# A change to a kernel

A Trainium2 kernel in raw Bass. Each change is traced through the code before it is run; then its result is given, and at the end why.

## The inputs

The reference program's inputs, by name, type and shape:

~~~text
x: float32 [4, 512, 512]
ctx_2048: float32 [4, 512, 512]
mask_BxS2_bk0: bool [4, 512]
L0_attn_q_w: float32 [512, 512]
L0_attn_q_b: float32 [512]
L0_attn_kv_w: float32 [1024, 512]
L0_attn_kv_b: float32 [1024]
L0_attn_o_w: float32 [512, 512]
L0_xattn_gamma: float32 []
L0_ffn_w_gate: float32 [2048, 512]
L0_ffn_w_up: float32 [2048, 512]
L0_ffn_w_down: float32 [512, 2048]
L1_attn_Wqkv: float32 [512, 1536]
L1_attn_bqkv: float32 [1536]
L1_attn_Wo: float32 [512, 512]
L1_attn_bo: float32 [512]
L1_ffn_gate_up_packed: int32 [2816, 64]
L1_ffn_gate_up_scales: float16 [4, 2816]
L1_ffn_down_packed: int32 [512, 176]
L1_ffn_down_scales: float16 [11, 512]
~~~

## The kernel

This version passes the check below. Parts that the changes do not touch are left out, as marked.

~~~python
from contextlib import ExitStack
import concourse.bass as bass
import numpy as np
from concourse import mybir
F32 = mybir.dt.float32
F32R = mybir.dt.float32r
BF16 = mybir.dt.bfloat16
F16 = mybir.dt.float16
I32 = mybir.dt.int32
U32 = mybir.dt.uint32
U8 = mybir.dt.uint8
U16 = mybir.dt.uint16
# ... lines 13 to 15 left out
P = 128
B, S, D = 4, 512, 512
NT = S // P
NF = D // P
# ... lines 20 to 23 left out
class Memory:
    def __init__(self, nc, tiles, names, stage):
        self.nc, self.tiles, self.names, self.stage, self.sems = nc, tiles, names, stage, []
    def sbuf(self, name, shape, dt=F32, side="left"):
        return self.tiles.enter_context(self.nc.sbuf_tensor(f"{self.stage}_{name}", shape, dt, side=side))
    def sem(self, name):
        self.sems.append(self.names.enter_context(self.nc.semaphore(f"{self.stage}_{name}")))
        return self.sems[-1]
class Past:
    def __init__(self, norm, names, sems):
# ... lines 34 to 41 stand in the diff
    def __init__(self, nc, ctx, n):
        self.stats = ctx.enter_context(nc.sbuf_tensor(f"norm{n}_stats", [P, NT, 6], F32))
        self.mean_var = ctx.enter_context(nc.sbuf_tensor(f"norm{n}_mean_var", [P, NT, 2], F32))
        self.var = ctx.enter_context(nc.sbuf_tensor(f"norm{n}_var_eps", [P, NT], F32))
        self.rstd = ctx.enter_context(nc.sbuf_tensor(f"norm{n}_rstd", [P, NT], F32))
        self.power = ctx.enter_context(nc.sbuf_tensor(f"norm{n}_power", [P, NT], F32))
def transpose_tiles(pe, bank, source, ident, tiles=4):
# ... lines 49 to 51 left out
def split_matmuls(pe, bank, lhs, rhs, tiles, before=None):
# ... lines 53 to 58 left out
def wait_apart(eng, past, *waits):
    eng.wait_ge(past, 1)
    for sem, value in waits:
# ... lines 62 to 64 left out
def wait_tile(eng, sem, b, t, per=1, k=None):
# ... lines 66 to 75 left out
class Norm:
    def __init__(self, m, X, tiles):
        self.X, self.stats, self.mean_var = X, tiles.stats, tiles.mean_var
        self.var, self.rstd, self.power = tiles.var, tiles.rstd, tiles.power
        self.power_set, self.summed, self.measured, self.averaged, self.var_ready, self.rstd_ready, self.normed = (
            m.sem(n) for n in ("power_set", "summed", "measured", "averaged", "var_ready", "rstd_ready", "normed"))
    def constants(self, dve):
        dve.memset(self.power[:], -0.5).then_inc(self.power_set, 1)
    def statistics(self, dve, b, t):
        wait_apart(dve, self.power_set, (self.summed, b * NT + t + 1))
        dve.bn_stats(self.stats[:, t, :], self.X[:, b, t, :]).then_inc(self.measured, 1)
        wait_apart(dve, self.power_set, (self.measured, b * NT + t + 1))
        dve.bn_aggr(self.mean_var[:, t, :], self.stats[:, t, :]).then_inc(self.averaged, 1)
    def variance(self, dve, b):
        dve.wait_ge(self.averaged, (b + 1) * NT)
        dve.tensor_scalar(self.var[:], self.mean_var[:, :, 1], LN_EPS, None, ALU.add).then_inc(self.var_ready, 1)
    def scale(self, dve, b, tiles=range(NT)):
        for t in tiles:
            dve.wait_ge(self.rstd_ready, b + 1)
            dve.tensor_scalar(self.X[:, b, t, :], self.X[:, b, t, :], self.mean_var[:, t, 0:1], self.rstd[:, t:t + 1],
                              ALU.subtract, ALU.mult).then_inc(self.normed, 1)
    def root(self, pool, b):
        pool.wait_ge(self.var_ready, b + 1)
        pool.tensor_tensor(self.rstd[:], self.var[:], self.power[:], ALU.pow).then_inc(self.rstd_ready, 1)
class TileNorm:
    def __init__(self, m, X, tiles):
        self.X, self.stats, self.mean_var = X, tiles.stats, tiles.mean_var
        self.var, self.rstd, self.power = tiles.var, tiles.rstd, tiles.power
        self.power_set, self.summed, self.measured, self.averaged, self.var_ready, self.rstd_ready, self.normed = (
            m.sem(n) for n in ("power_set", "summed", "measured", "averaged", "var_ready", "rstd_ready", "normed"))
# ... lines 106 to 109 left out
    def statistics(self, dve, b, t):
        if not there(b, t):
            return
        i = t % NT
        wait_apart(dve, self.power_set, (self.summed, b * NT + t + 1))
        dve.bn_stats(self.stats[:, i, :], self.tile(b, t)).then_inc(self.measured, 1)
        wait_apart(dve, self.power_set, (self.measured, b * NT + t + 1))
        dve.bn_aggr(self.mean_var[:, i, :], self.stats[:, i, :]).then_inc(self.averaged, 1)
        wait_tile(dve, self.averaged, b, t)
        dve.tensor_scalar(self.var[:, i:i + 1], self.mean_var[:, i, 1:2], LN_EPS, None,
                          ALU.add).then_inc(self.var_ready, 1)
    def root(self, pool, b, t):
        if not there(b, t):
            return
        i = t % NT
        wait_tile(pool, self.var_ready, b, t)
        pool.tensor_tensor(self.rstd[:, i:i + 1], self.var[:, i:i + 1], self.power[:, 0:1], ALU.pow).then_inc(self.rstd_ready, 1)
    def scale(self, dve, b, t):
        if not there(b, t):
            return
        i = t % NT
        wait_tile(dve, self.rstd_ready, b, t)
        dve.tensor_scalar(self.tile(b, t), self.tile(b, t), self.mean_var[:, i, 0:1], self.rstd[:, i:i + 1],
# ... lines 133 to 143 stand in the diff
        v_column = m.sbuf("v_column", [P, NF])
# ... lines 145 to 151 stand in the diff
        qkT = m.sbuf("qkT", [P, 2, NQ, S], F32R)
        v = m.sbuf("v", [P, 2, NT, D], F32R)
        probs = m.sbuf("probs", [P, NT, S])
        pT = m.sbuf("pT", [P, 2, NT, S], F32R)
# ... lines 156 to 158 left out
        norm = Norm(m, X, norm_tiles)
# ... lines 160 to 171 left out
        place = {group: n for n, group in enumerate(order)}
# ... lines 173 to 182 left out
        qk_ready, qk_rotated, qk_summed, qk_high, qk_low = (
            m.sem(n) for n in ("qk_ready", "qk_rotated", "qk_summed", "qk_high", "qk_low"))
        v_ready, v_biased, v_high, v_low = (m.sem(n) for n in ("v_ready", "v_biased", "v_high", "v_low"))
        scores_ready, neg_ready, probs_ready, p_turned, p_high, p_low = (
            m.sem(n) for n in ("scores_ready", "neg_ready", "probs_ready", "p_turned", "p_high", "p_low"))
# ... lines 188 to 195 left out
        def _(sp):
            for f in range(NF):
                sp.dma_start(x_raw[0][:, f], rows(xT_in[0])[:, f]).then_inc(xt_loaded[f], 16)
# ... lines 199 to 201 left out
            for c in range(NF):
                sp.dma_start(columns(w_raw[1], c), columns(rows(qk_wT[1]), c)).then_inc(k_loaded[c], 16)
            sp.dma_start(v_raw, rows(v_w)).then_inc(v_loaded, 16)
            sp.dma_start(o_raw, rows(o_wT)).then_inc(o_loaded, 16)
            def x_in_place(b):
                sp.dma_start(X[:, b], rows(x_in[b])).then_inc(x_loaded[b], 16)
            sp.wait_ge(w_low, NQ)
            for f in range(NF):
                sp.dma_start(xt[:, f], rows(xT_in[1])[:, f]).then_inc(xt_loaded[f], 16)
# ... lines 211 to 214 left out
            x_in_place(1)
            x_in_place(2)
            for b in range(2, B):
# ... lines 218 to 223 stand in the diff
                pool.wait_ge(qk_rotated, b * NQ + o + 1)
                if b * NQ + o >= 2:
                    pool.wait_ge(qk_high, b * NQ + o - 1)
                    pool.wait_ge(qk_low, b * NQ + o - 1)
# ... lines 228 to 230 left out
            def low(b, o):
                pool.wait_ge(qk_high, b * NQ + o + 1)
                pool.tensor_tensor(qkT[:, 1, o], qk[:, o % 2], qkT[:, 0, o].bitcast(F32), ALU.subtract).then_inc(qk_low, 1)
            for b in range(B):
                for o in range(NQ):
                    add(b, o)
                    if o >= 1:
                        low(b, o - 1)
# ... lines 239 to 245 stand in the diff
                act.dma_start(columns(w_raw[0], c), columns(rows(qk_wT[0]), c)).then_inc(q_loaded[c], 16)
            def x_highs(b):
                for f in range(NF):
# ... lines 249 to 251 left out
                    act.activation(xT[:, 0, f], x_raw[b][:, f], ACT.Copy).then_inc(x_high, 1)
# ... lines 253 to 256 left out
            def qk_highs(b, o):
                act.wait_ge(qk_summed, b * NQ + o + 1)
                if b and o == 0:
                    act.wait_ge(scores_ready, b * NT)
# ... lines 261 to 296 left out
        def _(dve):
# ... lines 298 to 307 left out
            def rotate(b, o):
# ... lines 309 to 314 left out
                for half in range(2):
                    to = slice(64 * half, 64 * half + 64)
                    at = slice(64 - 64 * half, 128 - 64 * half)
# ... lines 318 to 327 left out
            for b in range(B):
# ... lines 329 to 351 left out
                for t in range(NT):
                    dve.wait_ge(scores_ready, b * NT + t + 1)
# ... lines 354 to 367 left out
                dve.wait_ge(x_loaded[b], 16)
                for t in range(NT):
# ... lines 370 to 379 stand in the diff
                n = place[group]
                if n >= 4:
                    pe.wait_ge(*freed(*order[n - 4]))
                return bank(*group)[:]
            def project(b, o):
                w, c = divmod(o, NF)
# ... lines 386 to 389 left out
                split_matmuls(pe, take("qk", b, o), lambda a, k: wT[:, a, k, w, c * P:(c + 1) * P],
                              lambda a, k: xT[:, a, k], NF).then_inc(qk_ready, 1)
            def turn(b, t):
# ... lines 393 to 395 left out
                transpose_tiles(pe, banks[t], probs[:, t].rearrange("p (s n) -> p s n", s=NT), ident).then_inc(p_turned, 1)
# ... lines 397 to 400 left out
            for e in range(NF):
                to = take("fold", 0, e)
# ... lines 403 to 406 left out
            to = take("bias", 0, 0)
# ... lines 408 to 411 left out
            for b in range(B):
# ... lines 413 to 419 left out
                for t in range(NT):
                    split_matmuls(pe, take("scores", b, t), lambda a, k: qkT[:, a, k, t * P:(t + 1) * P],
                                  lambda a, k: qkT[:, a, NF + k], NF).then_inc(scores_ready, 1)
# ... lines 423 to 435 left out
        return Past(norm, names, m.sems)
class TernaryWeights:
    FF = 4 * D
    CHUNK = FF
# ... lines 440 to 452 stand in the diff
        raw = [self.raw[n // 4][:, n % 4] for n in range(8)]
        self.chunks = raw + [raw[n] for n in (2, 3, 6, 7)]
        halves = [raw[n].bitcast(BF16)[:, h * self.CHUNK:(h + 1) * self.CHUNK] for n in (0, 1, 4, 5) for h in range(2)]
        self.homes = [self.first[:]] + halves[:7]
    def load(self, sp, n, sources):
        w, c = divmod(n, 4)
        columns = rows(sources[w])[:, :, c * D:(c + 1) * D] if w < 2 else rows(sources[w])[:, 4 * c:4 * c + 4]
        sp.dma_start(self.chunks[n].rearrange("p (k n) -> p k n", k=4), columns).then_inc(self.loaded[n], 16)
    def sum(self, act, n, half, junk=None):
        w, c = divmod(n, 4)
        junk = self.first[:].bitcast(F32) if junk is None else junk
        act.wait_ge(self.loaded[n], 16)
        act.wait_ge(self.summed, 2 * n + half)
        act.activation(junk, self.chunks[n][:, half * 1024:half * 1024 + 1024], ACT.Abs,
                       accum_out=self.sums[:, w, 2 * c + half:2 * c + half + 1]).then_inc(self.summed, 1)
    def total(self, dve, of, n):
        dve.wait_ge(self.summed, 8 * of.stop)
        dve.tensor_reduce(self.sums2[:, of], self.sums[:, of], AX, ALU.add).then_inc(self.totals, 1)
    def means(self, dve, of, bank, n):
        dve.wait_ge(self.spread, n)
        dve.tensor_scalar(self.mean[:, of], bank, 1.0 / float(self.FF * D), self.EPS, ALU.mult, ALU.max).then_inc(self.measured, 1)
        dve.wait_ge(self.measured, n)
        dve.reciprocal(self.rate[:, of], self.mean[:, of]).then_inc(self.rated, 1)
    def shift(self, dve, n):
        dve.wait_ge(self.rated, n // 8 + 1)
        dve.tensor_scalar(self.chunks[n], self.chunks[n], self.rate[:, n // 4:n // 4 + 1], ROUND, ALU.mult,
# ... lines 479 to 481 left out
        dve.tensor_scalar(self.chunks[n], self.chunks[n], ROUND + 1, ROUND - 1, ALU.min, ALU.max).then_inc(self.clipped, 1)
    def keep(self, act, n, home=None):
# ... lines 484 to 508 stand in the diff
        neg = m.sbuf("neg", [P, 2, TILES])
        total = m.sbuf("total", [P, 2, TILES])
        inverse = m.sbuf("inverse", [P, 2, TILES])
        spread = m.sbuf("spread", [P, 2, D])
        part = m.sbuf("part", [P, 2, D])
# ... lines 514 to 522 stand in the diff
        inverted, o_ready, spread_ready, spread_kept, scaled = (
            m.sem(n) for n in ("inverted", "o_ready", "spread_ready", "spread_kept", "scaled"))
        def kept(n):
            g, k = divmod(n, TILES)
# ... lines 527 to 530 left out
        def turned_tile(n):
            g, k = divmod(n, TILES)
            h, q = divmod(k, NF)
            return (pT[:, g % 2, h, :, q * P:(q + 1) * P], banks[3 + n % 2][:].rearrange("p (l q) -> p l q", l=NF))
        @block.sync
        def _(sp):
            past.over(sp)
            sp.dma_start(gamma[:], gamma_in.to_broadcast([P, 1])).then_inc(gamma_loaded, 16)
# ... lines 539 to 551 stand in the diff
                    sp.dma_start(cT[:, b % 2], rows(ctxT_in[b])).then_inc(cT_loaded[b % 2], 16)
                if FIRST_LOAD <= g < FIRST_LOAD + 8:
                    weights.load(sp, g - FIRST_LOAD, w_ternary)
            for n in (8, 9):
                sp.wait_ge(weights.kept, n - 5)
                weights.load(sp, n, w_ternary)
        @block.gpsimd
        def _(pool):
            past.over(pool)
# ... lines 561 to 593 stand in the diff
        @block.scalar
        def _(act):
            past.over(act)
            for n in range(ALL + TILES + 1):
                g, k = divmod(n, TILES)
# ... lines 599 to 605 left out
                if 0 <= t < ALL and t % TILES in BY_ACT:
# ... lines 607 to 609 left out
                    to, source = turned_tile(t)
                    act.activation(to, source, ACT.Copy).then_inc(kept_by_act, 1)
# ... lines 612 to 617 left out
                if k in (3, 5) and FIRST_SUM <= g < FIRST_SUM + 8:
                    weights.sum(act, g - FIRST_SUM, (3, 5).index(k))
                if (g, k) in KEEP_AT:
                    weights.keep(act, KEEP_AT.index((g, k)))
        @block.vector
        def _(dve):
            past.over(dve)
            norm.constants(dve)
            dve.wait_ge(gamma_loaded, 16)
# ... lines 627 to 632 stand in the diff
                t = n - LAG
                if 0 <= t < ALL and t % TILES not in BY_ACT:
                    dve.wait_ge(p_turned, t + 1)
                    if t // TILES >= 2:
                        dve.wait_ge(o_ready, t // TILES - 1)
                    to, source = turned_tile(t)
                    dve.tensor_copy(to, source).then_inc(kept_by_dve, 1)
                if k == 2 and 1 <= g <= PAIRS:
# ... lines 641 to 645 left out
                if k == 1 and 2 <= g <= PAIRS + 1:
# ... lines 647 to 651 left out
                    dve.tensor_tensor(part[:, j % 2], banks[5 + j % 2][:], spread[:, j % 2], ALU.mult).then_inc(scaled, 1)
                if k == 3 and 2 <= g <= PAIRS + 1:
                    norm.statistics(dve, 0, g - 2)
                if k == 4 and 3 <= g <= PAIRS + 2:
                    norm.scale(dve, 0, g - 3)
                if g == MEANS - 1 and k == 6:
                    weights.total(dve, slice(0, 2), 1)
                if g == MEANS and k == 5:
                    weights.means(dve, slice(0, 2), banks[7][:, 0:2], 1)
                if (g, k) in SHIFT_AT:
                    weights.shift(dve, SHIFT_AT.index((g, k)))
                if (g, k) in CLIP_AT:
# ... lines 664 to 676 stand in the diff
                        last = pe.matmul(banks[n % 3][:], xS[:, g % 2, h, q * P:(q + 1) * P], part_of_c[:, g % 2, h],
                                         start=c == 0, stop=c == 1)
                    last.then_inc(scores_ready, 1)
                if g == MEANS and k == 3:
# ... lines 681 to 683 left out
                    pe.matmul(banks[7][:, 0:2], weights.ones[:], weights.sums2[:, 0:2], start=True,
                              stop=True).then_inc(weights.spread, 1)
                t = n - LAG
                if 0 <= t < ALL:
# ... lines 688 to 693 stand in the diff
                    j, f0 = g - 1, k - 4
                    b, pair = divmod(j, NT)
                    if f0 == 0:
# ... lines 697 to 701 left out
                    for f in (f0, f0 + 1):
                        for hh in range(NH):
                            at = slice(DH * hh, DH * hh + DH)
                            last = pe.matmul(banks[5 + j % 2][at, :], cT[:, b % 2, f, pair * P + DH * hh:pair * P + DH * hh + DH],
                                             pT[:, j % 2, hh, f], start=f == 0, stop=f == NF - 1)
                    if f0 == 2:
                        last.then_inc(o_ready, 1)
                        pe.wait_ge(gamma_ready, 1)
# ... lines 710 to 714 left out
                        for qq in range(NF):
                            for hh in range(NH):
                                at = slice(DH * hh, DH * hh + DH)
# ... lines 718 to 721 left out
def ternary_ffn(nc, block, names, past, w_ternary, weights, hadamard, X, norm_tiles, banks, ident):
    FF = 4 * D
    NA = FF // P
    CH = FF // D
    TILES = B * NT
# ... lines 727 to 729 left out
    with ExitStack() as ctx:
# ... lines 731 to 739 left out
        rate = m.sbuf("rate", [P, NT])
# ... lines 741 to 753 left out
        norm = TileNorm(m, X, norm_tiles)
# ... lines 755 to 781 left out
        place = {use: n for n, use in enumerate(order)}
# ... lines 783 to 807 left out
        def _(act):
            past.over(act)
            SUM_AT = ((0, 2), (0, 3), (1, 0), (1, 1), (1, 2), (1, 3), (2, 0), (2, 1))
            def silus(t, c):
# ... lines 812 to 819 left out
                if (t, c) in SUM_AT:
                    n, half = divmod(SUM_AT.index((t, c)), 2)
# ... lines 822 to 967 left out
        def _(pe):
# ... lines 969 to 988 left out
            def step(t):
                gate_up(t, 0)
                gate_up(t, 1)
                if tile(t - 3):
                    pe.wait_ge(yq_ready, t - 2)
                    for g in range(2):
                        to = take("yT", t - 3, g).bitcast(BF16)
# ... lines 996 to 998 left out
                if tile(t - 2):
                    pe.wait_ge(butterfly, 3 * (t - 1))
                    for g in range(CH):
                        to = take("zT", t - 2, g)
# ... lines 1003 to 1010 left out
                if tile(t - 2):
                    for c in range(CH):
                        pe.wait_ge(zT_ready, CH * (t - 2) + c + 1)
                        to = take("y", t - 2, c)
# ... lines 1015 to 1018 left out
                if tile(t + 1):
                    n = t + 1
                    pe.wait_ge(q_ready, n + 1)
                    to = take("qT", n, 0).bitcast(BF16)
# ... lines 1023 to 1041 left out
def causal_attention(nc, block, names, past, gpsimd_copies, wqkv, qk_bias, v_bias, wo, bo_row, later, own_head, X, norm_tiles, banks, ident):
    DH, GH = 32, 4
    GROUPS = B * NF
    STEPS = 11
    SCALE = DH ** -0.5
    MASKED = -10000.0
    TILE = (3, 3, 3, 3, 2, 2, 2, 2, 1, 1, 0)
    FIRST = (0, 1, 2, 3, 0, 1, 2, 3, 0, 2, 0)
    HEADS = (1, 1, 1, 1, 1, 1, 1, 1, 2, 2, 4)
# ... lines 1051 to 1054 left out
    BY_ACT = (1, 3, 4, 5, 7, 8, 9)
# ... lines 1056 to 1064 left out
    with ExitStack() as ctx:
# ... lines 1066 to 1075 left out
        xT = m.sbuf("xT", [P, 2, NF, S], F32R)
# ... lines 1077 to 1093 left out
        norm = Norm(m, X, norm_tiles)
# ... lines 1095 to 1107 left out
        qk_ready, qk_high, qk_low, v_ready, v_kept, sums_ready, tails_kept = (
            m.sem(n) for n in ("qk_ready", "qk_high", "qk_low", "v_ready", "v_kept", "sums_ready", "tails_kept"))
        q_stacked, k_stacked = ([m.sem(f"{x}_stacked_by_sync"), by_gpsimd] for x, by_gpsimd in zip("qk", gpsimd_copies))
        scores_ready, masked, tops_ready, neg_ready, probs_ready, p_turned, kept_by_act, kept_by_dve = (
            m.sem(n) for n in ("scores_ready", "masked", "tops_ready", "neg_ready", "probs_ready", "p_turned",
                               "kept_by_act", "kept_by_dve"))
# ... lines 1114 to 1121 left out
        def raw(n):
            at = (pT[:].rearrange("p r h t -> p (r h t)"), oT[:].rearrange("p f s -> p (f s)"),
# ... lines 1124 to 1134 left out
        def unit_kept(n):
            G, u = divmod(n, NU)
            first = sum(one in BY_ACT for one in range(u))
# ... lines 1138 to 1140 left out
        def tile(n):
            G, k = divmod(n, STEPS)
            i, h, heads = TILE[k], FIRST[k], HEADS[k]
# ... lines 1144 to 1146 left out
        def stack(eng, G, j, by):
            to, stacked = ((qS, q_stacked), (kS, k_stacked))[j]
            eng.wait_ge(qk_low, 2 * G + j + 1)
            if G >= 2 and j == 0:
                eng.wait_ge(scores_ready, (G - 1) * STEPS)
            for c, part in enumerate(PARTS[j]):
                for h in (2 * by, 2 * by + 1):
                    eng.dma_start(to[DH * c:DH * c + DH, G % 2, h].bitcast(F32),
                                  qk[DH * h:DH * h + DH, j, part].bitcast(F32)).then_inc(stacked[by], 16)
        @block.sync
        def _(sp):
            past.over(sp)
            sp.dma_start(bias[:], qk_bias).then_inc(bias_loaded, 16)
            for n, (w, c) in enumerate(pieces):
                if n == 4:
                    stack(sp, 0, 0, 0)
                    stack(sp, 0, 1, 0)
                sp.dma_start(raw(n), piece(rows(wqkv), w, c)).then_inc(w_loaded[n], 16)
            sp.dma_start(w_o[:], rows(wo)).then_inc(wo_loaded, 16)
            for to, source in ((v_column[:], v_bias), (bo, bo_row.to_broadcast([P, D])),
                               (step_in[:], later[:, :, 0:LATER]), (own, own_head[0:LATER])):
                sp.dma_start(to, source).then_inc(consts, 16)
# ... lines 1169 to 1174 stand in the diff
            pool.memset(lowest[:], MASKED).then_inc(masks, 1)
            for i in range(NT):
                pool.memset(count[:, i * GH:(i + 1) * GH], float(P * (NT - 1 - i))).then_inc(masks, 1)
# ... lines 1178 to 1182 left out
            pool.wait_ge(masks, 4 + NT)
            pool.tensor_copy(mask[:], wT[:, 0:P]).then_inc(masks, 1)
            stack(pool, 0, 0, 1)
# ... lines 1186 to 1193 stand in the diff
                    stack(pool, G, 0, 1)
                    stack(pool, G, 1, 1)
                if g == 2:
# ... lines 1197 to 1200 left out
            norm.root(pool, B - 1)
        @block.scalar
        def _(act):
# ... lines 1204 to 1206 left out
            def x_highs(b, f, bank):
                act.wait_ge(x_turned, b * NF + f + 1)
                act.activation(xT[:, 0, f], banks[bank][:], ACT.Copy).then_inc(x_high, 1)
            def high(G, j):
                act.wait_ge(qk_ready, 2 * G + j + 1)
# ... lines 1212 to 1240 left out
            def exps(n):
                G = n // STEPS
                view, i, h, heads, columns = tile(n)
# ... lines 1244 to 1248 left out
                for one in range(heads):
                    at = columns.start + one
# ... lines 1251 to 1285 left out
        def _(dve):
# ... lines 1287 to 1315 left out
            def tops(n):
                G, k = divmod(n, STEPS)
                view, i, h, heads, columns = tile(n)
# ... lines 1319 to 1413 left out
        def _(pe):
# ... lines 1415 to 1424 left out
            def project(G, j, n):
                at = slice(j * D + G % NF * P, j * D + (G % NF + 1) * P)
# ... lines 1427 to 1459 left out
            def score(n):
                G, k = divmod(n, STEPS)
                view, i, h, heads, _ = tile(n)
# ... lines 1463 to 1578 left out
GU = 1408
NI = GU // P
class Fp4Weights:
    UNPACK = 2.0 ** 14
    NG = 4
    ROOM = 3
    def __init__(self, nc, ctx, names):
        GW = 2 * P
        m = self.m = Memory(nc, ctx, names, "fp4_weights")
        self.values = m.sbuf("values", [P, self.NG, NI, GW], F32R)
        self.raw = m.sbuf("raw", [P, self.NG, self.ROOM, GW], U16)
        self.bits = m.sbuf("bits", [P, 2, self.NG, GW], U16)
        self.size = m.sbuf("size", [P, self.NG, GW], U16)
        self.shift = m.sbuf("shift", [P, 1], I32)
        self.scales16 = m.sbuf("scales16", [P, self.NG * NI * 2], F16)
        self.scales = m.sbuf("scales", [P, self.NG, NI, 2])
        self.x_sorted = m.sbuf("x_sorted", [P, NT, D])
        self.loaded = [m.sem(f"loaded_{slot}") for slot in range(self.ROOM)]
        self.scales_loaded, self.scaled, self.shifts_set, self.fields, self.packed, self.unpacked, self.sorted_x = (
            m.sem(n) for n in ("scales_loaded", "scaled", "shifts_set", "fields", "packed", "unpacked", "sorted_x"))
    def load(self, sp, i, gu_packed):
        words = gu_packed.rearrange("(g j) i c -> j g i c", g=self.NG)
        if i >= self.ROOM:
            sp.wait_ge(self.packed, i - self.ROOM + 1)
        for nibble in range(4):
            sp.dma_start(self.raw[32 * nibble:32 * nibble + 32, :, i % self.ROOM],
                         words[:, :, i]).then_inc(self.loaded[i % self.ROOM], 16)
# ... lines 1606 to 1613 left out
    def cut(self, dve, i):
# ... lines 1615 to 1618 left out
        bits, raw, size = (a.bitcast(U32) for a in (self.bits[:, i % 2], self.raw[:, :, i % self.ROOM], self.size[:]))
# ... lines 1620 to 1632 left out
def memory_attention(nc, block, names, past, ctx_in, ctxT_in, mask_in, weights, fp4_in, X, norm_tiles, banks, ident):
    SCALE = D ** -0.5
    DROPPED = 2.0 ** 105
    TILES = B * NT
# ... lines 1637 to 1641 left out
    with ExitStack() as stack:
        m = Memory(nc, stack, names, "memory")
        raw_turned = m.sbuf("raw_turned", [P, NF, S])
        raw = m.sbuf("raw", [P, NT, D])
# ... lines 1646 to 1651 left out
        xT = m.sbuf("xT", [P, 2, 2, NF, P], F32R)
# ... lines 1653 to 1660 left out
        norm = TileNorm(m, X, norm_tiles)
# ... lines 1662 to 1667 left out
        scores_ready, tops_ready, neg_ready, probs_ready, p_turned, p_high, p_low = (
            m.sem(n) for n in ("scores_ready", "tops_ready", "neg_ready", "probs_ready", "p_turned", "p_high", "p_low"))
# ... lines 1670 to 1676 left out
        def _(sp):
            past.over(sp)
            gu_packed, gu_scales = fp4_in
            def key_piece(b, k):
                sp.wait_ge(key_low, max(NF * (b - 1) + k + 1, 0))
                sp.dma_start(raw_turned[:, k], rows(ctxT_in[b])[:, k]).then_inc(key_loaded[k], 16)
            def value_piece(b, k):
                sp.wait_ge(value_low, max(NT * (b - 1) + k + 1, 0))
                sp.dma_start(raw[:, k], rows(ctx_in[b])[:, k]).then_inc(value_loaded[k], 16)
            def load_mask(b):
                sp.wait_ge(drop_ready, b)
                sp.dma_start(mask[:], mask_in[b].to_broadcast([P, S])).then_inc(mask_loaded, 16)
# ... lines 1689 to 1697 left out
            for i in range(weights.ROOM):
                weights.load(sp, i, gu_packed)
            for k in range(NT):
# ... lines 1701 to 1706 stand in the diff
                if t == 0 and b + 1 < B:
                    load_mask(b + 1)
                    for k in range(NT):
                        value_piece(b + 1, k)
                for i in range(weights.ROOM, NI):
                    if CUT_AT[i - weights.ROOM] + 1 == s:
                        weights.load(sp, i, gu_packed)
        @block.gpsimd
        def _(pool):
            past.over(pool)
            def make_drop(b):
# ... lines 1718 to 1721 left out
                pool.tensor_scalar(drop[:, b % 2], mask[:], DROPPED, -DROPPED, ALU.mult, ALU.add).then_inc(drop_ready, 1)
            def low(b, k):
                pool.wait_ge(value_high, NT * b + k + 1)
                pool.tensor_tensor(values[:, b % 2, 1, k], raw[:, k], values[:, b % 2, 0, k].bitcast(F32),
                                   ALU.subtract).then_inc(value_low, 1)
            pool.wait_ge(norm.power_set, 1)
            make_drop(0)
            for k in range(NT):
# ... lines 1730 to 1737 stand in the diff
                for piece in next_pieces(s, VALUES_AT):
                    low(*piece)
        @block.scalar
        def _(act):
            past.over(act)
            def x_highs(s):
                act.wait_ge(x_turned, s + 1)
                if s >= 2:
                    act.wait_ge(scores_ready, s - 1)
                act.activation(xT[:, s % 2, 0], tiles(banks[s % 2]), ACT.Copy).then_inc(x_high, 1)
# ... lines 1748 to 1752 left out
            def key(b, k):
                act.wait_ge(key_loaded[k], 16 * (b + 1))
                if b >= 2:
                    act.wait_ge(scores_ready, NT * (b - 1))
# ... lines 1757 to 1910 left out
def fp4_ffn(nc, block, names, past, weights, d_packed, d_scales, out, X, norm_tiles, banks, ident):
    UNPACK = 2.0 ** 14
    RMS_EPS = 1e-6
    NG = 4
    STEPS = B * NI
    SLOTS = 3
    ENDS = [(b, range(NT)) for b in range(B - 1)] + [(B - 1, range(0, 2)), (B - 1, range(2, NT))]
    with ExitStack() as stack:
# ... lines 1919 to 1925 left out
        xT = m.sbuf("xT", [P, 2, NG, S], F32R)
# ... lines 1927 to 1933 left out
        norm = Norm(m, X, norm_tiles)
# ... lines 1935 to 1949 left out
        def scale(n, g, half):
            return scales[:, g, n % NI, half:half + 1]
        def columns(end):
            b, tiles = end
            return slice(tiles.start, tiles.stop)
        @block.sync
        def _(sp):
# ... lines 1957 to 1962 stand in the diff
                    sp.dma_start(rows(out[b])[:, t], X[:, b, t, :]).then_inc(stored, 16)
            sp.wait_ge(stored, 16 * B * NT)
        @block.gpsimd
        def _(pool):
            past.over(pool)
            def low(n):
                pool.wait_ge(h_high, n + 1)
                pool.tensor_tensor(hT[:, n % SLOTS, 1], up[:, n % 2], hT[:, n % SLOTS, 0].bitcast(F32),
                                   ALU.subtract).then_inc(h_low, 1)
            def invert(k):
                pool.wait_ge(meaned, k + 1)
                at = columns(ENDS[k])
                pool.tensor_tensor(inverse[:, at], mean_square[:, at], norm.power[:, at], ALU.pow).then_inc(rooted, 1)
            def root(k):
                pool.wait_ge(norm.var_ready, k + 1)
                at = columns(ENDS[k])
                pool.tensor_tensor(norm.rstd[:, at], norm.var[:, at], norm.power[:, at], ALU.pow).then_inc(norm.rstd_ready, 1)
# ... lines 1980 to 1987 stand in the diff
                pool.tensor_tensor(gate[:, n % 2, 0], gate[:, n % 2, 0], gate[:, n % 2, 1], ALU.add).then_inc(gate_summed, 1)
                if n:
# ... lines 1990 to 1994 left out
                pool.tensor_tensor(up[:, n % 2], up[:, n % 2], gate[:, n % 2, 0], ALU.mult).then_inc(h_ready, 1)
# ... lines 1996 to 2001 left out
        def _(act):
# ... lines 2003 to 2008 left out
            def first(n):
# ... lines 2010 to 2058 left out
        def _(dve):
            past.over(dve)
            norm.constants(dve)
            def d_cut(i):
                slot, parts = source(i)
# ... lines 2064 to 2104 left out
            def mean(k):
                b, tiles = ENDS[k]
                dve.wait_ge(squared, b * NT + tiles.stop)
                at = columns(ENDS[k])
# ... lines 2109 to 2115 left out
            def variance(k):
                b, tiles = ENDS[k]
                dve.wait_ge(norm.averaged, b * NT + tiles.stop)
                at = columns(ENDS[k])
                dve.tensor_scalar(norm.var[:, at], norm.mean_var[:, at, 1], LN_EPS, None, ALU.add).then_inc(norm.var_ready, 1)
# ... lines 2121 to 2165 left out
        def _(pe):
# ... lines 2167 to 2180 left out
            def sums(n, g, half, ready):
# ... lines 2182 to 2239 left out
def decoder_kernel(nc, ins, out):
    with ExitStack() as ctx:
        X = ctx.enter_context(nc.sbuf_tensor("X", [P, B, NT, D], F32))
        eye = ctx.enter_context(nc.sbuf_tensor("eye", [P, P], F32))
        norm_tiles = [NormTiles(nc, ctx, n) for n in range(2)]
        banks = [ctx.enter_context(nc.psum_tensor(f"bank{n}", [P, 512], F32)) for n in range(8)]
        ident = eye[:]
        eye_ready = ctx.enter_context(nc.semaphore("eye_ready"))
        gpsimd_copies = [ctx.enter_context(nc.semaphore(f"{x}_stacked_by_gpsimd")) for x in "qk"]
        with nc.Block() as block:
# ... lines 2250 to 2256 left out
            @block.tensor
            def _(pe):
                pe.wait_ge(eye_ready, 2)
# ... lines 2260 to 2273 stand in the diff
            causal = causal_attention(nc, block, names(), ternary, gpsimd_copies, i["wqkv"], i["causal_bias"], i["causal_v_bias"], i["wo"], i["bo"],
                                      i["later"], i["own_head"], X, norm_tiles[1], banks, ident)
            ternary.names.close()
            weight_names.close()
            with ExitStack() as shared:
                weights = Fp4Weights(nc, shared, names())
                fp4_in = (i["gu_packed"], i["gu_scales"])
                memory = memory_attention(nc, block, names(), causal, i["ctx"], i["ctxT"], i["mask"], weights, fp4_in, X, norm_tiles[0], banks, ident)
# ... lines 2282 to 2284 left out
        with nc.Block() as block:
            @block.gpsimd
            def _(pool):
                for sem in [eye_ready] + gpsimd_copies + weights.m.sems + fp4.sems:
                    pool.sem_clear(sem)
def rope_tables():
    half = P // 2
    inv_freq = (np.float32(1.0) / np.float32(10000.0) ** (np.arange(half, dtype=np.float32) / np.float32(half)))
    angles = np.arange(S, dtype=np.float32)[None, :] * inv_freq.astype(np.float32)[:, None]
    cos, sin = np.cos(angles).astype(np.float32), np.sin(angles).astype(np.float32)
# ... lines 2295 to 2307 left out
def lay_out(a):
    cos, sin = (np.stack([t * np.float32(P ** -0.5), t], axis=1) for t in rope_tables())
    later, own_head = causal_tables()
    ca = np.ascontiguousarray
    qk_bias = np.concatenate([a["L0_attn_q_b"], a["L0_attn_kv_b"][:D]]).reshape(2 * NF, P)
# ... lines 2313 to 2348 left out
~~~

## The check

Each version is built for the chip and then run in the instruction-level simulator with its race detector on. The run must end, and the outputs must be finite and agree with the reference within bounds. A version can fail by a data race, a semaphore race, a deadlock, NaN or inf, wrong values, a read of memory that it has not written, or a refusal by the build. The simulator fills memory that was never written with NaN and refuses most reads of bytes that still belong to an earlier tile.

## Change 1, to the kernel above

~~~diff
--- before.py
+++ after.py
@@ -34,8 +34,8 @@
         self.norm, self.names, self.sems = norm, names, sems
     def over(self, eng):
         eng.wait_ge(self.norm.summed, B * NT)
-    def clear(self, eng, variance):
-        eng.wait_ge(variance, 1)
+    def clear(self, eng, variance, n=1):
+        eng.wait_ge(variance, n)
         for sem in self.sems:
             eng.sem_clear(sem)
 class NormTiles:
@@ -133,11 +133,12 @@
                           ALU.subtract, ALU.mult).then_inc(self.normed, 1)
 def rows(ap):
     return ap.rearrange("(t p) n -> p t n", p=P)
-def rope_attention(nc, block, names, x_in, xT_in, qk_wT, v_w, o_wT, qk_bias, qk_bias_turned, v_bias, cos, sin, X, norm_tiles, banks, ident):
+def rope_attention(nc, block, names, pairs, x_in, xT_in, qk_wT, v_w, o_wT, qk_bias, qk_bias_turned, v_bias, cos, sin, X, norm_tiles, banks, ident):
     NQ = 2 * NF
     with ExitStack() as ctx:
         m = Memory(nc, ctx, names, "rope")
         wT = m.sbuf("wT", [P, 2, NF, 2, D], F32R)
+        xt = m.sbuf("xt", [P, NF, S])
         fold = m.sbuf("fold", [P, 2, NF, D], F32R)
         bias = m.sbuf("bias", [P, NQ])
         bias_turned = m.sbuf("bias_turned", [P, NQ])
@@ -145,7 +146,6 @@
         fold_bias = m.sbuf("fold_bias", [P, D])
         cosT = m.sbuf("cosT", [P, 2, S])
         sinT = m.sbuf("sinT", [P, 2, S])
-        xt = m.sbuf("xt", [P, NF, S])
         xT = m.sbuf("xT", [P, 2, NF, S], F32R)
         rot = m.sbuf("rot", [P, 2, 2, S])
         qk = m.sbuf("qk", [P, 2, S])
@@ -218,6 +218,10 @@
                 sp.wait_ge(x_low, b * NF)
                 for f in range(NF):
                     sp.dma_start(xt[:, f], rows(xT_in[b])[:, f]).then_inc(xt_loaded[f], 16)
+            sp.wait_ge(norm.normed, NT)
+            sp.wait_ge(qk_ready, B * NQ)
+            pairs.load(sp, 0)
+            pairs.load(sp, 1)
         @block.gpsimd
         def _(pool):
             def add(b, o):
@@ -239,7 +243,8 @@
                     if b and o == 5:
                         norm.root(pool, b - 1)
                 low(b, NQ - 1)
-            norm.root(pool, B - 1)
+            pairs.stack(pool, 0)
+            pairs.stack(pool, 1)
         @block.scalar
         def _(act):
             for c in range(NF):
@@ -370,10 +375,6 @@
                     dve.wait_ge(out_ready, b * NT + t + 1)
                     dve.scalar_tensor_tensor(out=X[:, b, t, :], in0=bank("out", b, t)[:], scalar=inverse[:, t:t + 1],
                                              in1=X[:, b, t, :], op0=ALU.mult, op1=ALU.add).then_inc(norm.summed, 1)
-            for t in range(NT):
-                norm.statistics(dve, B - 1, t)
-            norm.variance(dve, B - 1)
-            norm.scale(dve, B - 1)
         @block.tensor
         def _(pe):
             def take(*group):
@@ -440,13 +441,13 @@
     EPS = 1e-5
     def __init__(self, nc, ctx, names):
         m = self.m = Memory(nc, ctx, names, "weights")
-        self.raw = [m.sbuf(f"raw{w}", [P, 4, self.CHUNK]) for w in range(2)]
-        self.first = m.sbuf("first", [P, self.CHUNK], BF16)
-        self.sums = m.sbuf("sums", [P, 3, 8])
-        self.sums2 = m.sbuf("sums2", [P, 3])
-        self.mean = m.sbuf("mean", [P, 3])
-        self.rate = m.sbuf("rate", [P, 3])
-        self.ones = m.sbuf("ones", [P, P])
+        self.raw = [m.sbuf(f"raw{w}", [P, 4, self.CHUNK], side="right") for w in range(2)]
+        self.first = m.sbuf("first", [P, self.CHUNK], BF16, side="right")
+        self.sums = m.sbuf("sums", [P, 3, 8], side="right")
+        self.sums2 = m.sbuf("sums2", [P, 3], side="right")
+        self.mean = m.sbuf("mean", [P, 3], side="right")
+        self.rate = m.sbuf("rate", [P, 3], side="right")
+        self.ones = m.sbuf("ones", [P, P], side="right")
         self.loaded = [m.sem(f"loaded_{n}") for n in range(12)]
         self.ones_set, self.summed, self.totals, self.spread, self.measured, self.rated, self.shifted, self.clipped, self.kept = (
             m.sem(n) for n in ("ones_set", "summed", "totals", "spread", "measured", "rated", "shifted", "clipped", "kept"))
@@ -484,25 +485,60 @@
         act.wait_ge(self.clipped, n + 1)
         act.wait_ge(self.kept, n)
         act.activation(self.homes[n] if home is None else home, self.chunks[n], ACT.Copy, bias=-ROUND).then_inc(self.kept, 1)
-def head_attention(nc, block, names, past, ctx_in, ctxT_in, gamma_in, w_ternary, weights, X, norm_tiles, banks, ident):
+class HeadPairs:
+    SCALE = 64 ** -0.5
+    def __init__(self, nc, names, ctx_in, X):
+        m = self.m = Memory(nc, None, names, "pairs")
+        self.ctx_in, self.X = ctx_in, X
+        self.start = -(-nc.sbuf_base // 32) * 32
+        def place(name, n, dt):
+            return nc.alloc_sbuf_tensor_at(f"pairs_{name}", [P, 2, 2, D], dt, offset=self.start + n * 4 * 4 * D)
+        self.xd, self.cd = place("xd", 0, F32), place("cd", 1, F32)
+        self.xS, self.cH, self.cL = place("xS", 2, F32R), place("cH", 3, F32R), place("cL", 4, F32R)
+        self.loaded = [m.sem(f"loaded_{slot}") for slot in range(2)]
+        self.scaled_x, self.high_c, self.high_x, self.low_c, self.stacked = (
+            m.sem(n) for n in ("scaled_x", "high_c", "high_x", "low_c", "stacked"))
+    def room(self, m):
+        return m.sbuf("pairs", [P, 5, 2, 2, D])
+    def load(self, sp, g):
+        b, pair = divmod(g, NT)
+        for half in range(2):
+            for h in range(2):
+                to, at = slice(64 * half, 64 * half + 64), slice(64 * h, 64 * h + 64)
+                sp.dma_start(self.xd[to, g % 2, h], self.X[at, b, pair, :]).then_inc(self.loaded[g % 2], 16)
+                sp.dma_start(self.cd[to, g % 2, h],
+                             self.ctx_in[b, pair * P + 64 * h:pair * P + 64 * h + 64]).then_inc(self.loaded[g % 2], 16)
+    def stack(self, pool, g):
+        xd, cd, xS, cH, cL = (tile[:, g % 2] for tile in (self.xd, self.cd, self.xS, self.cH, self.cL))
+        pool.wait_ge(self.loaded[g % 2], 128 * (g // 2 + 1))
+        pool.tensor_scalar(cH, cd, 1.0, 1.0, ALU.mult, ALU.mult).then_inc(self.high_c, 1)
+        pool.tensor_scalar(xd, xd, self.SCALE, 1.0, ALU.mult, ALU.mult).then_inc(self.scaled_x, 1)
+        pool.wait_ge(self.scaled_x, g + 1)
+        pool.tensor_scalar(xS, xd, 1.0, 1.0, ALU.mult, ALU.mult).then_inc(self.high_x, 1)
+        pool.wait_ge(self.high_c, g + 1)
+        pool.tensor_tensor(cL, cd, cH.bitcast(F32), ALU.subtract).then_inc(self.low_c, 1)
+        pool.wait_ge(self.high_x, g + 1)
+        pool.wait_ge(self.low_c, g + 1)
+        pool.tensor_tensor(xS[64:P], xd[64:P], xS[64:P].bitcast(F32), ALU.subtract).then_inc(self.stacked, 1)
+        pool.wait_ge(self.stacked, g + 1)
+def head_attention(nc, block, names, past, pairs, ctxT_in, gamma_in, w_ternary, weights, X, norm_tiles, banks, ident):
     DH, NH = 64, 2
     TILES = NH * NF
     PAIRS = B * NT
     ALL = PAIRS * TILES
-    SCALE = DH ** -0.5
     LAG = 3
     BY_ACT = (1, 3, 4, 6, 7)
     FIRST_LOAD, FIRST_SUM, MEANS = 1, 3, 13
+    PAST_STATISTICS_AT = ((0, 3), (0, 5), (0, 7), (1, 0))
+    PAST_SCALE_AT = ((3, 0), (3, 2), (3, 5), (3, 7))
+    CLEAR_AT = PAIRS - NT + 1
     SHIFT_AT = ((14, 2), (14, 7), (15, 6), (16, 2))
     CLIP_AT = ((14, 6), (15, 2), (15, 7), (16, 6))
     KEEP_AT = ((15, 5), (16, 1), (16, 3), (16, 6))
     with ExitStack() as ctx:
         m = Memory(nc, ctx, names, "heads")
-        xd = m.sbuf("xd", [P, 2, NH, D])
-        cd = m.sbuf("cd", [P, 2, NH, D])
-        xS = m.sbuf("xS", [P, 2, NH, D], F32R)
-        cH = m.sbuf("cH", [P, 2, NH, D], F32R)
-        cL = m.sbuf("cL", [P, 2, NH, D], F32R)
+        pairs.room(m)
+        xS, cH, cL = pairs.xS, pairs.cH, pairs.cL
         cT = m.sbuf("cT", [P, 2, NF, S])
         probs = m.sbuf("probs", [P, 4, D])
         pT = m.sbuf("pT", [P, 2, NH, NF, D])
@@ -514,9 +550,7 @@
         gamma = m.sbuf("gamma", [P, 1])
         gamma_eye = m.sbuf("gamma_eye", [P, P])
         norm = TileNorm(m, X, norm_tiles)
-        gamma_loaded, gamma_ready, scaled_x, high_c, high_x, low_c, stacked = (
-            m.sem(n) for n in ("gamma_loaded", "gamma_ready", "scaled_x", "high_c", "high_x", "low_c", "stacked"))
-        loaded = [m.sem(f"loaded_{slot}") for slot in range(2)]
+        gamma_loaded, gamma_ready = m.sem("gamma_loaded"), m.sem("gamma_ready")
         cT_loaded = [m.sem(f"cT_loaded_{slot}") for slot in range(2)]
         scores_ready, neg_ready, probs_ready, p_turned, kept_by_act, kept_by_dve = (
             m.sem(n) for n in ("scores_ready", "neg_ready", "probs_ready", "p_turned", "kept_by_act", "kept_by_dve"))
@@ -539,13 +573,12 @@
             for g in range(PAIRS):
                 b, pair = divmod(g, NT)
                 if g >= 2:
-                    sp.wait_ge(stacked, g - 1)
-                for half in range(2):
-                    for h in range(NH):
-                        to, at = slice(64 * half, 64 * half + 64), slice(64 * h, 64 * h + 64)
-                        sp.dma_start(xd[to, g % 2, h], X[at, b, pair, :]).then_inc(loaded[g % 2], 16)
-                        sp.dma_start(cd[to, g % 2, h],
-                                     ctx_in[b, pair * P + 64 * h:pair * P + 64 * h + 64]).then_inc(loaded[g % 2], 16)
+                    sp.wait_ge(pairs.stacked, g - 1)
+                    if g == PAIRS - NT:
+                        sp.wait_ge(past.norm.normed, B * NT)
+                    pairs.load(sp, g)
+                if g == CLEAR_AT:
+                    past.clear(sp, norm.var_ready, 3)
                 if pair == 1:
                     if b >= 2:
                         sp.wait_ge(o_ready, (b - 1) * NT)
@@ -561,33 +594,18 @@
             pool.memset(weights.ones[:], 1.0).then_inc(weights.ones_set, 1)
             pool.wait_ge(norm.power_set, 1)
             def stack(g):
-                slot = g % 2
-                pool.wait_ge(loaded[slot], 128 * (g // 2 + 1))
-                if g >= 2:
-                    pool.wait_ge(scores_ready, (g - 1) * TILES)
-                pool.tensor_scalar(cH[:, slot], cd[:, slot], 1.0, 1.0, ALU.mult, ALU.mult).then_inc(high_c, 1)
-                pool.tensor_scalar(xd[:, slot], xd[:, slot], SCALE, 1.0, ALU.mult, ALU.mult).then_inc(scaled_x, 1)
-                pool.wait_ge(scaled_x, g + 1)
-                pool.tensor_scalar(xS[:, slot], xd[:, slot], 1.0, 1.0, ALU.mult, ALU.mult).then_inc(high_x, 1)
-                pool.wait_ge(high_c, g + 1)
-                pool.tensor_tensor(cL[:, slot], cd[:, slot], cH[:, slot].bitcast(F32), ALU.subtract).then_inc(low_c, 1)
-                pool.wait_ge(high_x, g + 1)
-                pool.wait_ge(low_c, g + 1)
-                pool.tensor_tensor(xS[64:P, slot], xd[64:P, slot], xS[64:P, slot].bitcast(F32),
-                                   ALU.subtract).then_inc(stacked, 1)
-                pool.wait_ge(stacked, g + 1)
+                pool.wait_ge(scores_ready, (g - 1) * TILES)
+                pairs.stack(pool, g)
             def add(g):
                 b, pair = divmod(g, NT)
                 pool.wait_ge(scaled, g + 1)
                 pool.tensor_tensor(X[:, b, pair, :], part[:, g % 2], X[:, b, pair, :], ALU.add).then_inc(norm.summed, 1)
-            stack(0)
-            stack(1)
             for g in range(PAIRS):
                 if g + 2 < PAIRS:
                     stack(g + 2)
+                if g == 0:
+                    past.norm.root(pool, B - 1)
                 add(g)
-                if g == 1:
-                    past.clear(pool, norm.var_ready)
                 if g >= 1:
                     norm.root(pool, 0, g - 1)
             norm.root(pool, 0, PAIRS - 1)
@@ -627,6 +645,12 @@
             dve.tensor_scalar(gamma_eye[:], ident, gamma[:, 0:1], None, ALU.mult).then_inc(gamma_ready, 1)
             for n in range((PAIRS - 1) * TILES + 29):
                 g, k = divmod(n, TILES)
+                if (g, k) in PAST_STATISTICS_AT:
+                    past.norm.statistics(dve, B - 1, PAST_STATISTICS_AT.index((g, k)))
+                if (g, k) == (1, 1):
+                    past.norm.variance(dve, B - 1)
+                if (g, k) in PAST_SCALE_AT:
+                    past.norm.scale(dve, B - 1, (PAST_SCALE_AT.index((g, k)),))
                 if n < ALL:
                     dve.wait_ge(scores_ready, n + 1)
                     dve.tensor_reduce(neg[:, g % 2, k:k + 1], banks[n % 3][:], AX, ALU.max, negate=True).then_inc(neg_ready, 1)
@@ -664,13 +688,12 @@
                     weights.clip(dve, CLIP_AT.index((g, k)))
         @block.tensor
         def _(pe):
-            past.over(pe)
             for n in range(ALL + TILES):
                 g, k = divmod(n, TILES)
                 h, q = divmod(k, NF)
                 if n < ALL:
                     if k == 0:
-                        pe.wait_ge(stacked, g + 1)
+                        pe.wait_ge(pairs.stacked, g + 1)
                     if n >= 3:
                         pe.wait_ge(probs_ready, n - 2)
                     for c, part_of_c in enumerate((cH, cL)):
@@ -688,6 +711,8 @@
                     pe.wait_ge(probs_ready, t + 1)
                     if t >= 2:
                         pe.wait_ge(*kept(t - 2))
+                    else:
+                        past.over(pe)
                     transpose_tiles(pe, banks[3 + t % 2], probs[:, t % 4].rearrange("p (l q) -> p l q", l=NF),
                                     ident).then_inc(p_turned, 1)
                 if g >= 1 and k in (4, 6):
@@ -1169,6 +1194,8 @@
             for G in range(1, GROUPS):
                 stack(sp, G, 0, 0)
                 stack(sp, G, 1, 0)
+                if G == NF + 5:
+                    past.clear(sp, norm.var_ready)
         @block.gpsimd
         def _(pool):
             past.over(pool)
@@ -1186,8 +1213,6 @@
             stack(pool, 0, 1, 1)
             for G in range(1, GROUPS + 1):
                 b, g = divmod(G, NF)
-                if G == NF + 3:
-                    past.clear(pool, norm.var_ready)
                 if b and g == 3:
                     norm.root(pool, b - 1)
                 if G < GROUPS:
@@ -1701,6 +1726,8 @@
                 value_piece(1, k)
             for s in range(1, TILES):
                 b, t = divmod(s, NT)
+                if s == 6:
+                    past.clear(sp, norm.var_ready)
                 if t == NT - 1 and b + 2 < B:
                     for k in range(NF):
                         key_piece(b + 2, k)
@@ -1730,8 +1757,6 @@
                 low(0, k)
             for s in range(TILES + 2):
                 b, t = divmod(s, NT)
-                if s == 2:
-                    past.clear(pool, norm.var_ready)
                 norm.root(pool, 0, s - 2)
                 if t == DROP_AT and b + 1 < B:
                     make_drop(b + 1)
@@ -1957,6 +1982,7 @@
             past.over(sp)
             sp.dma_start(d_raw[:], d_packed).then_inc(d_loaded, 16)
             sp.dma_start(d_scale[:], d_scales.to_broadcast([4, 32, 5, D])).then_inc(ds_loaded, 16)
+            past.clear(sp, norm.var_ready)
             for b in range(B):
                 for t in range(NT):
                     sp.wait_ge(norm.normed, b * NT + t + 1)
@@ -1980,8 +2006,6 @@
             pool.wait_ge(norm.power_set, 1)
             for n in range(STEPS):
                 b, i = divmod(n, NI)
-                if n == NI + 5:
-                    past.clear(pool, norm.var_ready)
                 if b and i == 5:
                     root(b - 1)
                 pool.wait_ge(gate_odd, 2 * n + 2)
@@ -2260,14 +2284,17 @@
             def names():
                 return ctx.enter_context(ExitStack())
             i = ins
-            rope = rope_attention(nc, block, names(), i["x"], i["xT"], (i["q_wT"], i["k_wT"]), i["v_w"], i["o_wT"],
+            heads_names = names()
+            pairs = HeadPairs(nc, heads_names, i["ctx"], X)
+            rope = rope_attention(nc, block, names(), pairs, i["x"], i["xT"], (i["q_wT"], i["k_wT"]), i["v_w"], i["o_wT"],
                                   i["qk_bias"], i["qk_bias_turned"], i["v_bias"], i["cos"], i["sin"], X, norm_tiles[0], banks, ident)
             with ExitStack() as shared:
                 weight_names = names()
                 weights = TernaryWeights(nc, shared, weight_names)
                 w_ternary = (i["w_gate"], i["w_up"], i["w_down"])
-                heads = head_attention(nc, block, names(), rope, i["ctx"], i["ctxT"], i["gamma"], w_ternary, weights, X, norm_tiles[1], banks, ident)
+                heads = head_attention(nc, block, heads_names, rope, pairs, i["ctxT"], i["gamma"], w_ternary, weights, X, norm_tiles[1], banks, ident)
                 rope.names.close()
+                heads.sems += pairs.m.sems
                 ternary = ternary_ffn(nc, block, names(), heads, w_ternary, weights, i["hadamard"], X, norm_tiles[0], banks, ident)
                 heads.names.close()
             ternary.sems += weights.m.sems
~~~

### Trace

1. The diff, hunk by hunk.
 - `Past.clear` takes `n=1`.
 - Rope: takes `pairs`. `xt` moves to just after `wT`. sp waits `norm.normed` 4 and `qk_ready` 32, then runs `pairs.load` 0 and 1. Pool runs `pairs.stack` 0 and 1 instead of `norm.root(B-1)`. The DVE norm tail of batch 3 is removed.
 - `TernaryWeights`: seven tensors get `side="right"`.
 - `HeadPairs`: five fixed-address tensors and seven semaphores.
 - Heads: `pairs.room`. sp loads only g>=2, waits `normed` 16 at g=12 and clears at g=13. Pool runs `past.norm.root` at g=0. DVE runs the past statistics, variance and scale at listed steps. PE's `past.over` moves to t=0,1.
 - Causal, memory and fp4: the clear moves from pool to sp.
 - Top level: `heads_names` is shared, and `heads.sems += pairs.m.sems`.

2. Addresses. Each pair tensor is [P,2,2,512] of 4 bytes, 8192 bytes per partition, and `n * 4 * 4 * D` steps 8192. The five span 40960. Rope's `wT` is 2·4·2·512·4 = 32768 and the moved `xt` is 8192, 40960 together. So xd, cd, xS and cH lie on `wT`, and cL lies on `xt`. In heads, `pairs.room(m)` is the first left-side tensor and takes 5·8192 = 40960. Since the weights went right, it begins at the same base, so `cT` starts behind cL. `self.start` rounds the base to 32. That the placed tensor leaves `sbuf_base` alone is builder behaviour not visible here; the reservation through `room` only makes sense that way.

3. Are `wT` and `xt` dead when `pairs.load` writes? `project` increments `qk_ready` once per (b,o), 4·8 = 32, and `sp.wait_ge(qk_ready, B * NQ)` needs all of them. The printed readers of `wT` are the projections. `xt` is read to form the `xT` that the same projections consume, both halves (`lambda a, k: xT[:, a, k]`). The waits of `project` are left out, but without them the passing version would race. Pool's writes to xS, cH and cL follow `loaded` 128. That comes from 8 DMAs of 16, each issued after the sp waits. Closed, as far as the printed lines reach.

4. Is X[:,0,0] and X[:,0,1] final at that load? `norm.normed` counts one per tile, so 4 means batch 0 is scaled. Its next writer is heads' `add(0)`, behind `scaled`, scores and `stacked`, hence behind the load. Nothing in rope waits on sp's tail or on pool's stacks, so no cycle arises.

5. PE without `past.over`. Heads n=0,1,2 write banks 0,1,2 after `pairs.stacked` 1, possibly before rope's last DVE reads of the out banks. Which banks are those? `take` waits for `order[n - 4]`, a ring of four, while `turn` writes `banks[t]`, t=0..3, with no take. The ring must therefore be banks 4..7; the definition of `bank` is left out. Banks 0..3 are read for pT high and low, which the out matmuls consume before PE reaches heads in program order. The Trainium skill's TensorE page has matmuls start and complete in program order. Heads' first write outside banks 0..2 is the transpose into 3 + t%2. t=0 gives bank 3 and t=1 gives bank 4, each behind `past.over(pe)`. Banks 5, 6 and 7 come at g>=1. No collision follows.

6. Deferred norm, for deadlock.
 - Pool at g=0: stack(2) needs scores 8 and `loaded[0]` 256. sp supplies that after stacked 1.
 - Pool then waits past `var_ready` 4. DVE gives it at (1,1), before that step's scores wait, having needed scores 9. PE's n=8 needs `stacked` 2, done in rope. DVE up to there needs no `add` and no heads root.
 - add(0) needs `scaled` 1 from (2,1). PE at (2,0) needs stacked 3, which is stack(2), already past.
 - DVE at (3,0) needs `rstd_ready` 4, which pool gave before add(0).
 - DVE at (3,4) needs heads' root 0. Pool gives it after add(1), whose `scaled` 2 comes at (3,1).
 No cycle.

7. Deferred norm, for data. Statistics at (0,3), (0,5), (0,7), (1,0) give `averaged` 16, and `variance` waits (3+1)·4 = 16. The tiles are `norm_tiles[0]`, while heads uses `norm_tiles[1]`. `rstd` is rewritten by root(3) only after `var_ready` 4, which stands behind scale(2) on DVE. Each added DVE read of a DVE result has its wait: `summed`, `measured`, `averaged`.

8. X of batch 3 goes to xd at g=12, behind `sp.wait_ge(past.norm.normed, B * NT)`. The count is 12 in rope plus 4 at (3,0), (3,2), (3,5), (3,7), which is 16. Stacked 11 waits for scores 72 and stands behind add(7), whose `scaled` 8 comes at (9,1), so the wait is met without g=12. Batches 1 and 2 (g=4..11) are scaled on DVE before the last `summed` increments that `past.over(sp)` awaits. The skill's PSUM page gives VectorE a strict FIFO queue. X of batch 3 is next written by add(12), after the load.

9. Heads' slots. The load for g waits stacked g-1. That last op waits `low_c` and `high_x`, so xd and cd are free. stack(g) waits scores (g-1)·8, so PE has left the slot. For the last, g=15: `loaded[1]` 128·8 = 1024, 8 loads of 128. Correct.

10. Clear of rope's semaphores at g=13. `var_ready` 3 comes from DVE at (4,3), after (3,7), so every past wait of DVE is over. Pool's past root precedes add(2), which (4,3) needs. PE's last past wait is at n=4. `normed` 16 was awaited by sp itself. Can ternary, whose semaphores may reuse these, start before the clear? It waits heads' summed 16, hence stack(14), hence load 14, which sp issues after the clear. Ordered.

11. Pair semaphores sit in `heads_names`. `heads.sems += pairs.m.sems` runs before `ternary_ffn` is built, so its clear includes them. The total number of live semaphores does not grow.

12. The other clears.
 - Causal: at G=9 sp waits `var_ready` 1. Pool needed it at G=7 before its stack(7), so it does not depend on sp's later stacks. Stack(10) follows the clear and orders it before the final sums. Pool's own `past.over` precedes its stacks, which batch 0's scores need.
 - Memory: s=6 comes after the pieces of batches 1 and part of 2. `var_ready` 1 is tile 0's, formerly usable by pool at s=2. The batch 3 key pieces at s=7 carry the order on.
 - fp4: the clear follows the d loads and waits `var_ready` 1, which `normed` 1 would need anyway.

13. Weights on the right keep their size and are first written after `past.over`: `weights.load` at g>=1 and the memset of `ones`. Left and right together hold what the left held before. In `stack`, `tile[:, g % 2]` is [P,2,D], the shape of the old slot views, and the engines and dtypes are the same SBUF ones on pool.

14. Weighing. No fault was met. The riskiest new access is the load into `wT` while rope still runs, closed by `sp.wait_ge(qk_ready, B * NQ)`. Next is PE's early write to banks 0..2, closed by the four-bank ring and by the transposes being consumed. The residue is the unprinted `bank`, the unprinted rope views, and the aliasing placement call. The forecast is a pass.

Verdict before the run: it passes the check (chance of passing: 83 in 100).

### Result

The version passed the check. It also gave the right result on a Trainium2 chip.

## Why change 1 passed

A near version failed with a semaphore race:

~~~text
SemaphoreRace: SP (I-2339) clears semaphore 115:rope_rstd_ready from 4 to 0 and is not ordered after DVE (I-3571)'s wait for it >= 4, which this update can make false again: on hardware the wait may pass before that, after it, or never.
~~~

From that version to this one:

~~~diff
--- before.py
+++ after.py
@@ -35,6 +35,6 @@
     def over(self, eng):
         eng.wait_ge(self.norm.summed, B * NT)
-    def clear(self, eng, variance):
-        eng.wait_ge(variance, 1)
+    def clear(self, eng, variance, n=1):
+        eng.wait_ge(variance, n)
         for sem in self.sems:
             eng.sem_clear(sem)
@@ -532,5 +532,5 @@
     PAST_STATISTICS_AT = ((0, 3), (0, 5), (0, 7), (1, 0))
     PAST_SCALE_AT = ((3, 0), (3, 2), (3, 5), (3, 7))
-    CLEAR_AT = 6
+    CLEAR_AT = PAIRS - NT + 1
     SHIFT_AT = ((14, 2), (14, 7), (15, 6), (16, 2))
     CLIP_AT = ((14, 6), (15, 2), (15, 7), (16, 6))
@@ -575,8 +575,9 @@
                 if g >= 2:
                     sp.wait_ge(pairs.stacked, g - 1)
-                    sp.wait_ge(past.norm.normed, NT * (b + 1))
+                    if g == PAIRS - NT:
+                        sp.wait_ge(past.norm.normed, B * NT)
                     pairs.load(sp, g)
                 if g == CLEAR_AT:
-                    past.clear(sp, norm.var_ready)
+                    past.clear(sp, norm.var_ready, 3)
                 if pair == 1:
                     if b >= 2:
~~~

The easiest place to break is the clear of rope's semaphores, now on `sp` while DVE still runs rope's last scales in heads. `scale` waits `self.rstd_ready` for b + 1 = 4 at (3,0), (3,2), (3,5) and (3,7).

The near version cleared at g = 6 with `eng.wait_ge(variance, 1)`. Heads' first `var_ready` comes at (2,3), before all four scales. The wait on `pairs.stacked` 5 there reaches `stack(4)`. Pool issues that after `add(1)`, which needs `scaled` 2 from (3,1), so only the wait at (3,0) is surely past. `NT * (b + 1)` is 8 at g = 6, and rope itself already brings `normed` to 12. The message says just this: SP clears `rope_rstd_ready` from 4 to 0, unordered after a DVE wait for it >= 4. It does not name the step; likely one of (3,2), (3,5), (3,7).

Here `sp.wait_ge(past.norm.normed, B * NT)` stands at g = 12, before the clear at g = 13. The sixteenth increment follows the wait at (3,7). `past.clear(sp, norm.var_ready, 3)` closes it again: the third `var_ready` comes at (4,3). The counts come from the code; the rule that a clear must be ordered after every wait it can falsify comes from the message.

The trace in hindsight. The forecast was right. Step 10 decided it: `var_ready` 3 at (4,3), after (3,7), and sp's own wait for `normed` 16 put the clear behind every rope wait, though step 14 ranked other accesses as riskier. One phrase in step 12 is false: "after the pieces of batches 1 and part of 2". At s = 3 sp issues all key pieces of batch 2, at s = 4 all its value pieces, so batch 2 is complete by s = 6. Step 1 also miscounts: seven lines of `TernaryWeights` change, but `self.raw` makes two tensors, so eight tensors get `side="right"`; nothing rests on that count. Steps 2 (placement beside `sbuf_base`), 3 (waits of `project`), 5 (ring of banks 4 to 7) and 8 (where rope scales batches 1 and 2) rested on left-out lines or inference. The simulator pass shows no fault there in its model; the chip run gave the right result.

To carry over. When a semaphore clear moves to another engine while some of that stage's work is deferred into the next stage, list each other engine's last wait on each cleared semaphore and check that the clearing engine's waits up to the clear need an increment issued after it.
